# A change to a kernel

A Trainium2 kernel in raw Bass. Each change is traced through the code before it is run; then its result is given, and at the end why.

## The inputs

The reference program's inputs, by name, type and shape:

~~~text
L0_attn_x: float32 [4, 1024, 512]
L0_attn_wq: float32 [512, 512]
L0_attn_wk: float32 [512, 512]
L0_attn_wv: float32 [512, 512]
L0_attn_wo: float32 [512, 512]
L0_attn_bo: float32 [512]
L0_ffn_W1: float32 [2048, 512]
L0_ffn_b1: float32 [2048]
L0_ffn_W2: float32 [512, 2048]
L0_ffn_b2: float32 [512]
L1_attn_Wq: float32 [512, 512]
L1_attn_bq: float32 [512]
L1_attn_Wk: float32 [512, 512]
L1_attn_bk: float32 [512]
L1_attn_Wv: float32 [512, 512]
L1_attn_bv: float32 [512]
L1_attn_Wo: float32 [512, 512]
L1_attn_bo: float32 [512]
L1_ffn_W0: float32 [2048, 512]
L1_ffn_bias0: float32 [2048]
L1_ffn_W1: float32 [512, 2048]
L1_ffn_bias1: float32 [512]
~~~

## The kernel

This version passes the check below. Parts that the changes do not touch are left out, as marked.

~~~python
from contextlib import ExitStack
from dataclasses import dataclass
from dataclasses import dataclass
import numpy as np
import concourse.bass as bass
from concourse import mybir
F32 = mybir.dt.float32
F32R = mybir.dt.float32r
F16 = mybir.dt.float16
BF16 = mybir.dt.bfloat16
ALU = mybir.AluOpType
ACT = mybir.ActivationFunctionType
AX = mybir.AxisListType
P = 128
BATCH, SEQ, D, HID = 4, 1024, 512, 2048
HEADS = 16
HD = D // HEADS
KT = D // P
HT = HID // P
CH = 512
NCH = BATCH * SEQ // CH
CT = CH // P
GROUPS = D // P
HPG = P // HD
# ... lines 25 to 33 left out
class Phase(ExitStack):
# ... lines 35 to 37 left out
    def semaphore(self, name, start=0, by=None):
        handle = self.nc.alloc_semaphore(name=name)
        self.semaphores.append(handle)
        if start:
            (by or self.nc.gpsimd).sem_inc(handle, start)
        return handle
# ... lines 44 to 47 left out
def f32(ap):
    return ap.bitcast(F32)
# ... lines 50 to 54 left out
    def load(sp, first=0, last=len(jobs)):
        for n, (src, _, _) in list(enumerate(jobs))[first:last]:
# ... lines 57 to 60 left out
        for n, (_, hi, _) in enumerate(jobs):
            act.wait_ge(loaded[n % slots], 16 * (n // slots + 1))
            act.activation(hi, stage[:, n % slots, :], ACT.Copy).then_inc(hi_done, 1)
    def split_lo(dve, first=0, last=len(jobs)):
        for n, (_, hi, lo) in list(enumerate(jobs))[first:last]:
# ... lines 66 to 76 left out
def build_constants(nc, ctx):
    ident = ctx.enter_context(nc.sbuf_tensor("ident", [P, P], F32))
# ... lines 79 to 89 left out
class Scores:
# ... lines 91 to 112 left out
    def reduce_rows(self, dve, bank, junk, c, tile, g):
# ... lines 114 to 117 left out
        return dve.tensor_tensor_reduce(view(junk[:, 0:n]), bank, view(self.causal[:, SEQ - n:SEQ]), 1.0, FLOOR,
# ... lines 119 to 121 left out
    def negate_lo(self, dve, c):
        return dve.scalar_tensor_tensor(out=self.negmax[:, c, 1, :], in0=self.rowmax[:, c, :], scalar=-1.0,
# ... lines 124 to 130 stand in the diff
    PIECES, LENGTH = 12, 690
    STEP = (KT * HID - LENGTH) // (PIECES - 1)
    assert STEP * (PIECES - 1) + LENGTH == KT * HID and LENGTH >= STEP
    with Phase(nc) as ctx:
        sb = lambda n, s, d: ctx.enter_context(nc.sbuf_tensor(n, s, d))
        sem = ctx.semaphore
        w_hi = sb("p1_w_hi", [P, 3, KT, D], F32R)
        w_lo = sb("p1_w_lo", [P, 3, KT, D], F32R)
        xs = sb("p1_x", [P, KT, CH], F32)
        xT_hi = sb("p1_xT_hi", [P, 2, KT, CH], F32R)
        xT_lo = sb("p1_xT_lo", [P, 2, KT, CH], F32R)
# ... lines 142 to 149 left out
        jobs = [job for n, w in enumerate((wq, wk, wv)) for job in halves(w, w_hi[:, n, :, :], w_lo[:, n, :, :])]
        load_w, split_hi, split_lo, w_done, n_w = split_loader(nc, ctx, "p1_w", stage, jobs)
        const_done = sem("p1_const_done")
# ... lines 153 to 155 left out
        xt_lo = sem("p1_xt_lo")
        proj = sem("p1_proj")
# ... lines 158 to 163 stand in the diff
        w_max_turned, bound_step = sem("p1_w_max_turned"), sem("p1_bound_step")
        first_qk = [sem(f"p1_first_qk{u}") for u in range(2)]
# ... lines 166 to 168 left out
        x_v = x_t.rearrange("b (k p) (c t) -> b c p k t", p=P, c=2)
        raw_v = [w.rearrange("r n -> (r n)") for w in ffn_w]
        ENTRIES = [(0, t, g) for t in range(CT) for g in range(HPG)] + [(1, t, g) for t in range(CT) for g in range(HPG)]
# ... lines 172 to 184 left out
        with nc.Block() as block:
# ... lines 186 to 217 left out
            def _(sp):
# ... lines 219 to 222 left out
                def stores(b, u, last=False):
                    i = 0
                    for c in range(2):
# ... lines 226 to 233 left out
                        for t in range(CT):
# ... lines 235 to 237 left out
                            sp.dma_start(dst_v, v_out[:, t, :].rearrange("p (g e) -> p g e", g=GROUPS)).then_inc(v_stored[t], 16)
# ... lines 239 to 244 left out
                def all_stored(b):
                    for k in range(4):
                        sp.wait_ge(qk_stored[k], 1 + 64 * (b + 1))
                    for t in range(CT):
                        sp.wait_ge(v_stored[t], 1 + 32 * (b + 1))
                stores(0, None)
                all_stored(0)
                stores(1, 0)
                first.load_v(sp, v_dram, 0, 0, first_v)
                stores(2, 1)
# ... lines 255 to 260 stand in the diff
                sp.wait_ge(max_loaded, 16 * 2)
            @block.tensor
            def _(pe):
                pe.sem_inc(proj, 2 * OUTS)
                def scores(k):
                    c, tile, g = ENTRIES[k]
                    if k == 0:
                        pe.wait_ge(bound_step, 1)
                        for n in range(2):
                            mm = pe.transpose(psum[:, 0, n * P:(n + 1) * P], w_max_cols[:, n, :], ident[:, :])
                        mm.then_inc(w_max_turned, 1)
                        pe.wait_ge(first_qk[0], 16 * QK_LOADS)
                        pe.wait_ge(const_done, CONSTS)
# ... lines 274 to 281 left out
                    for k0 in range(0, n, keys):
                        bank = psum[:, k % 2 if c == 0 else k0 // keys, 0:keys]
                        mm = pe.matmul(bank, first.qst[0][0:3 * HD, c, g, tile * P:(tile + 1) * P],
                                       first.kst[0][0:3 * HD, g, k0:k0 + keys], start=True, stop=True)
                    mm.then_inc(s_ready, 1)
                def body(b, last):
                    for c in range(2):
                        pe.wait_ge(xt_lo, 8 * b + 4 * c + 4)
                        for o in range(OUTS):
# ... lines 291 to 299 left out
                            for kt in range(KT):
                                for part in range(3):
                                    xp = (xT_hi, xT_lo, xT_hi)[part]
# ... lines 303 to 309 left out
                                    mm = pe.matmul(bank, lhsT, rhs, start=(n == 0), stop=(n == 3 * KT - 1))
# ... lines 311 to 411 left out
class Projection:
    wo: object
    bo: object
    w_hi: object
    w_lo: object
    bias: object
# ... lines 418 to 423 stand in the diff
    x1: object
    xT_hi: object = None
    xT_lo: object = None
    def tile(self, pe, bank, o_hi, o_lo, t):
        tok = slice(t * P, (t + 1) * P)
# ... lines 429 to 435 stand in the diff
    KD = 3 * HD
    STEPS = [([(0, 0)], "seseeseeeeseevo"), ([(0, 1), (0, 3)], "sesessevo"),
# ... lines 438 to 441 left out
    N_STEPS = len(STEPS)
    HALF_ENDS = [3, N_STEPS]
    ST_PER_UNIT = HPG * N_STEPS
    first_query = lambda c, j: max(0, P * j - CH * c)
    def blocks_of(n):
        out = []
        for at, (c, j) in enumerate(STEPS[n][0]):
# ... lines 449 to 455 left out
    with Phase(nc) as ctx:
        sb = lambda n, s, d: ctx.enter_context(nc.sbuf_tensor(n, s, d))
        sem = ctx.semaphore
        kst, qst, vs, max_rows, bound = first.kst, first.qst, first.vs, first.max_rows, first.bound
        probs = sb("p2_probs", [P, 2, HPG, CH], F32)
        ones = sb("p2_ones", [P, HD], F32)
# ... lines 462 to 470 left out
        TERN_STEPS = 7
# ... lines 472 to 477 left out
        const_done = sem("p2_const_done")
# ... lines 479 to 486 left out
        st_ready = sem("p2_st_ready")
# ... lines 488 to 496 left out
        o_stored = after.o_stored
        w_stage = tmp[0:2]
        o_stage = [vs[0][:, :, :].rearrange("p t e -> p (t e)"), tmp[2]]
        bias_stage = first.causal[:, 0:D]
        FIRST_TERN_DONE = TERN_STEPS * (NU - 2) + TERN_STEPS
        w_loaded, oo_loaded = sem("p2_w_loaded"), sem("p2_oo_loaded")
# ... lines 503 to 508 stand in the diff
        BEHIND = 5
        ROUND = SHORT[:BEHIND] + [(0, 1, None, None)] + SHORT[BEHIND:] + LONG[:BEHIND] + [(1, 0, None, None)] + LONG[BEHIND:]
# ... lines 511 to 551 left out
        ENTRY_AT = [sum(entries_in(order) for _, order in STEPS[:n]) for n in range(N_STEPS + 1)]
        assert ENTRY_AT[N_STEPS] == PER_ROUND
        PARTS = 4
        AFTER = [HALF_ENDS[c] % N_STEPS for c in range(2)]
        FROM = [ENTRY_AT[n] + entries_in(STEPS[n][1].split("o")[0]) for n in AFTER]
# ... lines 557 to 565 left out
        with nc.Block() as block:
            @block.gpsimd
            def _(pool):
# ... lines 569 to 576 left out
                def ternarize(i, n, last):
                    w, out = raw[n], eighth(tern[:, n, :].rearrange("p (k n) -> p k n", k=n_rows[n]), n, i)
                    before = TERN_STEPS * (2 * i + n)
# ... lines 580 to 583 left out
                    pool.wait_ge(tern_step, before + 2)
                    pool.sem_inc(passed, 1)
                    pool.tensor_tensor(out, tiles(above[n], n), tiles(below[n], n), ALU.subtract).then_inc(tern_step, 1)
                    pool.wait_ge(tern_step, before + 3)
                    pool.sem_inc(passed, 1)
                    pool.tensor_tensor(tiles(below[n], n), tiles(w, n), f32(out), ALU.mult).then_inc(tern_step, 1)
                    pool.wait_ge(tern_step, before + 4)
# ... lines 591 to 593 left out
                def fold_kept(i, n, fold):
                    half = TW >> fold + 1
                    dst = below[n][:, 0:half] if half > KEPT else kept[:, n, bass.ds(i, 1), :].rearrange("p o k -> p (o k)")
# ... lines 597 to 604 stand in the diff
                    for s in range(2):
                        for n in range(N_STEPS):
                            if last and s == 1 and n == 0:
                                pool.wait_ge(s_used, S_RING + PER_ROUND * (NU - 1))
# ... lines 609 to 611 left out
                            for g in range(HPG):
                                for at, (c, j, q0, col) in enumerate(diagonal(n)):
                                    blk = probs[:, n % 2, g, col:col + P]
                                    if at == 0:
                                        pool.wait_ge(p_ready, 2 + 2 * ST_PER_UNIT * i + ST_PER_UNIT * s + HPG * n + g + 1)
                                        pool.sem_inc(passed, 1)
                                    pool.affine_select(out=blk, in_=blk, compare_op=ALU.is_ge, fill=0.0, base=0,
# ... lines 619 to 623 left out
            def _(sp):
# ... lines 625 to 633 left out
                def store(u, c):
                    sp.wait_ge(o_normed, 1 + 2 * u + c + 1)
                    sp.dma_start(o_dram[u, :, c * CH:(c + 1) * CH], o_out[:, c, :]).then_inc(o_stored[c], 16)
                def load_projection():
# ... lines 638 to 641 left out
                    sp.wait_ge(v_done, N_STEPS * (NU - 1))
                    for k in range(2):
                        src = o_dram[2 * k:2 * k + 2, :, 0:CH].rearrange("g p t -> p g t")
                        sp.dma_start(o_stage[k].rearrange("p (g t) -> p g t", t=CH), src).then_inc(oo_loaded, 16)
# ... lines 646 to 653 stand in the diff
                        u = 2 * i + s
                        end = last and s == 1
# ... lines 656 to 660 left out
                        if not last:
                            for c in range(2):
                                sp.wait_ge(p_ready, 2 + ST_PER_UNIT * u + HPG * (N_STEPS if c else HALF_ENDS[0] + CT))
# ... lines 664 to 666 left out
                        else:
                            sp.wait_ge(lo_done, 2)
                            sp.dma_start(after.o_in, o_dram[0:GROUPS, :, CH:2 * CH].rearrange("g p t -> p g t")).then_inc(next_loaded, 16)
# ... lines 670 to 676 left out
            def _(pe):
                def before(u, s, kind, n):
# ... lines 679 to 691 left out
                def score_entry(banks, e, u, s):
# ... lines 693 to 702 left out
                    for half, (bank, free, value) in enumerate(banks):
# ... lines 704 to 706 left out
                        mm = pe.matmul(psum[:, bank, 0:keys], qst[slot][0:KD, c, g, tile * P:(tile + 1) * P],
                                       kst[slot][0:KD, g, k0:k0 + keys], start=True, stop=True)
                    mm.then_inc(s_ready, 1)
                def scores_T(u, s, n, g):
# ... lines 711 to 716 left out
                    for c, j, q0, col in blocks_of(n):
                        mm = pe.matmul(psum[:, bank, col:col + CH - q0], kst[s][0:KD + 2, g, j * P:(j + 1) * P],
                                       qst[s][0:KD + 2, c, g, q0:CH], start=True, stop=True)
                    mm.then_inc(st_ready, 1)
                def with_v(u, s, n):
# ... lines 722 to 726 left out
                    pe.wait_ge(p_ready, 2 + ST_PER_UNIT * u + HPG * (n + 1))
                    if diagonal(n):
                        pe.wait_ge(p_masked, 2 * PER_UNIT * u + masks_to(n))
                    for c, j, q0, col in blocks_of(n):
                        for g in range(HPG):
                            mm = pe.matmul(O_BANK[g * HD:(g + 1) * HD, q0:CH], vs[s][:, j, g * HD:(g + 1) * HD],
                                           probs[:, n % 2, g, col:col + CH - q0], start=(n == half_at), stop=(n + 1 in HALF_ENDS))
# ... lines 734 to 741 stand in the diff
                        for g in range(HPG):
                            mm = pe.matmul(SUM_BANK[g * HD:(g + 1) * HD, q0:CH], ones[:, :],
                                           probs[:, n % 2, g, col:col + CH - q0], start=(n == half_at), stop=(n + 1 in HALF_ENDS))
                    mm.then_inc(ones_done, 1)
                def entry(u, s, k, end):
                    if not end:
# ... lines 748 to 750 left out
                        score_entry(before(u, s, "e", k), e, u, s)
                    elif k == turned(1):
                        score_entry(before(u, s, "e", k), LAST_ROUND, u, s)
                def step_in_order(u, s, n, end, behind=None):
                    head, k = 0, ENTRY_AT[n]
                    for what in STEPS[n][1]:
# ... lines 757 to 762 left out
                        elif behind and what == "v":
                            with_v(*behind)
# ... lines 765 to 770 stand in the diff
                    for n, step in enumerate(steps[:2 * N_STEPS]):
                        if n + 1 < len(steps):
# ... lines 773 to 778 left out
                pe.wait_ge(const_done, 2)
                pe.wait_ge(lo_done, 5)
                pe.wait_ge(p_ready, 2 + ST_PER_UNIT * NU)
                pe.wait_ge(s_used, S_RING + PER_ROUND * (NU - 1) + 1)
# ... lines 783 to 785 left out
            def _(act):
                act.sem_inc(p_ready, 2)
                act.sem_inc(o_read, 1)
                def evacuate(u, c):
                    act.wait_ge(v_done, N_STEPS * u + HALF_ENDS[c])
                    act.wait_ge(o_normed, 1 + 2 * u + c)
                    act.activation(o_raw[:, :], O_BANK, ACT.Copy).then_inc(o_read, 1)
                def exponentials(u, s, n):
                    col = first_column(n)
                    act.wait_ge(ones_done, N_STEPS * u + n + 1)
                    for g in range(HPG):
                        st = HPG * n + g
# ... lines 798 to 805 stand in the diff
                    for n, (u, s, step) in enumerate(steps[:2 * N_STEPS]):
                        if n + 1 < len(steps):
                            exponentials(*steps[n + 1])
# ... lines 809 to 814 stand in the diff
                    ahead, c, tile, g = e
                    unit = u + ahead
                    dve.wait_ge(s_ready, at + 1)
                    if tile is None:
                        dve.wait_ge(max_loaded[c], 1 + MAX_LOADS * unit)
                        dve.tensor_copy(max_rows[:, c, :], psum[0:2 * PER_UNIT, banks[0], 0:P]).then_inc(s_used, 1)
# ... lines 821 to 885 left out
                def body(i, last):
                    for s in range(2):
# ... lines 888 to 895 left out
                        entries(u, s, TO[1], FROM[0])
                        normalize_between(u, 0, u, s, FROM[0])
# ... lines 898 to 901 left out
                                normalize(u, 1, part)
                        else:
# ... lines 904 to 909 stand in the diff
        self.psum, self.first, self.size, self.turns = psum, first, size, per_iter // size
        self.filled = [ctx.semaphore(f"{name}_filled{k}", 1 + len(range(k, before, size)), nc.vector) for k in range(size)]
        self.freed = [ctx.semaphore(f"{name}_freed{k}", 1, nc.tensor) for k in range(size)]
    def bank(self, m):
        return self.psum[:, self.first + m % self.size, :]
    def wait_free(self, pe, it, m):
        self.wait_freed(pe, m % self.size, it * self.turns + m // self.size)
    def wait_full(self, eng, it, m):
        self.wait_filled(eng, m % self.size, it * self.turns + m // self.size + 1)
    def wait_filled(self, eng, bank, n):
        eng.wait_ge(self.filled[bank], 1 + n)
    def wait_freed(self, eng, bank, n):
        eng.wait_ge(self.freed[bank], 1 + n)
    def fill(self, ins, m):
        return ins.then_inc(self.filled[m % self.size], 1)
    def free(self, ins, m):
        return ins.then_inc(self.freed[m % self.size], 1)
def partials(pe, bank, terms):
    for n, (lhsT, rhs) in enumerate(terms):
        mm = pe.matmul(bank, lhsT, rhs, start=(n == 0), stop=(n == len(terms) - 1))
    return mm
class LayerNorm:
    FROM = 2 * CT
    def __init__(self, nc, ctx, name):
        sem = lambda k: ctx.semaphore(f"{name}_{k}")
# ... lines 935 to 939 left out
        self.summed, self.got_stats, self.got_mean = sem("summed"), sem("got_stats"), sem("got_mean")
# ... lines 941 to 954 left out
    def find_statistics(self, dve, n, src):
        for t in range(CT):
            self.statistics_of(dve, n, t, src)
        self.aggregate(dve, n)
    def statistics_of(self, dve, n, t, src):
        dve.wait_ge(self.summed, self.FROM + n * CT + t + 1)
        dve.bn_stats(self.stats[:, t, :], src(t)).then_inc(self.got_stats, 1)
    def aggregate(self, dve, n):
        dve.wait_ge(self.got_stats, n * CT + CT)
        dve.sem_inc(self.passed, 1)
        for t in range(CT):
            dve.bn_aggr(self.meanvar[:, t, :], self.stats[:, t, :]).then_inc(self.got_mean, 1)
    def normalize_tiles(self, dve, n, src, dst):
        dve.wait_ge(self.got_rstd, n + 1)
        for t in range(CT):
            dve.tensor_scalar(dst(t), src(t), self.meanvar[:, t, 0:1], self.rstd[:, t:t + 1],
                              ALU.subtract, ALU.mult).then_inc(self.normed, 1)
def rows(vec):
    return vec.rearrange("(o n) -> o n", o=1).to_broadcast([P, vec.shape[0]])
def phase_out0(nc, psum, ident, x, o_dram, x1_dram, tern, kept, alpha, got, ffn0_b1, b1c):
    NT = tern.shape[2]
    PIECES = 4
# ... lines 977 to 984 stand in the diff
        squares = sb("p3_squares", [P, NT // PIECES], F16)
        counts = sb("p3_counts", [P, 2, PIECES], F32)
        totals = sb("p3_totals", [P, 4], F32)
        per_count = sb("p3_per_count", [P, 4], F32)
        ln = LayerNorm(nc, ctx, "p3_ln")
        banks = Banks(nc, ctx, "p3_bank", psum, 0, 8, 2 * CT, before=CT)
# ... lines 991 to 997 stand in the diff
        turned, xt_hi, xt_lo = sem("p3_turned"), sem("p3_xt_hi"), sem("p3_xt_lo")
        stored = got.x1_stored
        x_v = x.rearrange("b (c t p) d -> b c p t d", c=2, p=P)
        def load_o(eng, b, c):
            src = o_dram[bass.ds(4 * b, GROUPS), :, c * CH:(c + 1) * CH].rearrange("g p t -> p g t")
            eng.dma_start(o_in[c], src).then_inc(o_loaded[c], 16)
        def later_batches(eng, body):
            with eng.Fori(0, BATCH - 2) as b:
                body(b, False)
            body(BATCH - 2, True)
        with nc.Block() as block:
            @block.sync
            def _(sp):
# ... lines 1011 to 1013 left out
                def body(b, last):
                    for c in range(2):
                        if not last:
                            sp.wait_ge(ln.summed, ln.FROM + 8 * b + 4 * c + 4)
                            sp.dma_start(xs[:, c, :, :], x_v[b + 1, c]).then_inc(x_loaded[c], 16)
                        elif c == 0:
                            sp.wait_ge(o_lo_done, 2 * BATCH)
                            sp.wait_ge(stored[0], 1 + 16 * b)
                            sp.dma_start(got.x1, x1_dram[0].rearrange("(t p) d -> p t d", p=P)).then_inc(next_loaded, 16)
                        sp.wait_ge(ln.normed, 8 * b + 4 * c + 4)
# ... lines 1024 to 1029 stand in the diff
                def body(b, last):
                    for c in range(2):
                        ln.pool_part(pool, 2 * b + c)
                batches(pool, body)
            @block.scalar
            def _(act):
                def count(n, q):
                    part = f32(tern[:, n, q * NT // PIECES:(q + 1) * NT // PIECES])
# ... lines 1038 to 1050 stand in the diff
                        banks.wait_filled(act, CT * c + CT - 1, b + 1)
                        act.activation(o_hi[c], o_in[c], ACT.Copy).then_inc(o_hi_done, 1)
                        if not last:
                            act.wait_ge(o_lo_done, 2 * b + c + 3)
                            load_o(act, b + 2, c)
# ... lines 1056 to 1058 left out
                later_batches(act, body)
                for k in range(KT):
                    act.wait_ge(turned, k + 1)
# ... lines 1062 to 1078 stand in the diff
                        for t in range(CT):
                            m = CT * c + t
                            pe.wait_ge(ln.summed, ln.FROM + 8 * b + m + 1)
                            banks.fill(got.tile(pe, banks.bank(m), o_hi[c], o_lo[c], t), m)
                later_batches(pe, body)
                pe.wait_ge(next_loaded, 16)
                for k in range(KT):
                    pe.wait_ge(ln.summed, ln.FROM + 8 * (BATCH - 1) + k + 1)
                    for t in range(CT):
                        mm = pe.transpose(psum[:, k, t * P:(t + 1) * P], got.x1[:, t, k * P:(k + 1) * P], ident[:, :])
                    mm.then_inc(turned, 1)
# ... lines 1090 to 1115 stand in the diff
                            next_x()
                        ln.normalize_tiles(dve, 2 * b + c, tile, tile)
                def next_x():
                    dve.wait_ge(counted, 2 * PIECES)
                    dve.tensor_reduce(totals[:, 2:4], counts[:, :, :], AX.X, ALU.add).then_inc(reduced, 1)
                    for k in range(KT):
                        dve.wait_ge(xt_hi, k + 1)
                        dve.tensor_tensor(got.xT_lo[:, k, :], psum[:, k, :], f32(got.xT_hi[:, k, :]), ALU.subtract).then_inc(xt_lo, 1)
# ... lines 1124 to 1129 left out
                dve.tensor_tensor(alpha[:, :], psum[:, 0, 0:2], per_count[:, 2:4], ALU.mult).then_inc(alpha_step, 1)
def phase_ffn0(nc, psum, ident, tern, kept, alpha, b1c, b2, got, x1_dram, y_dram, y_stored, after):
# ... lines 1132 to 1138 stand in the diff
        xT_lo = [got.xT_lo, sb("p4_xT_lo", [P, KT, CH], F32R)[:, :, :]]
        BL = 32
        pieces, turned = got.x1.rearrange("p t d -> p (t d)"), after.x1
# ... lines 1142 to 1144 left out
        ys = after.ys[:, 1, :].rearrange("p (t d) -> p t d", t=CT)
        max_cols = sb("p4_max_cols", [P, P], F32)
# ... lines 1147 to 1153 stand in the diff
        bias_loaded, x_loaded, cleared = sem("p4_bias_loaded"), sem("p4_x_loaded"), sem("p4_cleared")
        x_turned = sem("p4_x_turned")
        xt_hi, xt_lo = sem("p4_xt_hi", KT, nc.vector), sem("p4_xt_lo", 2 + KT, nc.tensor)
# ... lines 1157 to 1163 left out
        with nc.Block() as block:
            @block.sync
            def _(sp):
                sp.dma_start(b2r[:, :], rows(b2)).then_inc(bias_loaded, 16)
                for c in range(2):
                    sp.wait_ge(got.x1_stored[c], 1 + 16 * BATCH)
# ... lines 1170 to 1206 left out
            def _(act):
# ... lines 1208 to 1211 left out
                def body(b, last):
                    for c in range(2):
                        for t in range(HT):
# ... lines 1215 to 1223 left out
                            H.wait_freed(act, m % 2, HT * b + m // 2 + 1)
                            act.activation(h_hi[:, t % 2, :], h[:, t % 2, :], ACT.Copy).then_inc(hh_done, 1)
                            if HT // 2 < t <= HT // 2 + KT and not (c and last):
                                x_hi(b + c, 1 - c, t - HT // 2 - 1)
                            if t == HT // 4 and not last:
                                act.wait_ge(w_loaded[c], 16 * b + 16)
                                act.activation(w_half(after.w_hi, b, c), w_stage[:, c, :], ACT.Copy).then_inc(w_hi_done, 1)
                batches(act, body)
            @block.tensor
            def _(pe):
                def hidden(b, c, t):
                    if t == 0:
# ... lines 1236 to 1244 stand in the diff
                        for a in range(CT):
                            m = CT * c + a
                            if t == 0:
                                Y.wait_free(pe, b, m)
                            tok = slice(a * P, (a + 1) * P)
                            for part, src in enumerate((h_hi, h_lo)):
                                mm = pe.matmul(Y.bank(m), src[:, t % 2, tok], tern2[:, t, :], start=(t == 0 and part == 0),
                                               stop=(t == HT - 1 and part == 1))
                            if t == HT - 1:
                                Y.fill(mm, m)
                        if t < HT - 1:
                            mm.then_inc(h_used, 1)
# ... lines 1257 to 1342 left out
    def hidden(self, pe, bank, c, t):
        return partials(pe, bank, [(w[k][:, t * P:(t + 1) * P], self.xT[:, c, k, :]) for k in range(KT) for w in (self.w0_hi, self.w0_lo)])
def phase_linear_attention(nc, psum, ident, got, y_dram, y_stored, x1_dram, wo, bq, bk, bv, bo, decay_row, decay_col, residual, x3_dram, after):
    TT = SEQ // P
    EXT = P + HPG
    with Phase(nc) as ctx:
        sb = lambda n, s, d: ctx.enter_context(nc.sbuf_tensor(n, s, d))
        sem = ctx.semaphore
# ... lines 1351 to 1354 left out
        w_hi = [got.w_hi[:, n, :, :] for n in range(3)] + [wo_hi]
        w_lo = [got.w_lo[:, n, :, :] for n in range(3)] + [wo_lo]
        ys, x1, quant = got.ys, got.x1, got.quant
# ... lines 1358 to 1369 left out
        bias = sb("p5_bias", [P, 3, D], F32)
# ... lines 1371 to 1376 left out
        A = Banks(nc, ctx, "p5_abank", psum, 0, 4, 4 + 2 * TT + 4 * KT)
# ... lines 1378 to 1393 left out
        x2_biased, next_loaded = sem("p5_x2_biased"), sem("p5_next_loaded")
# ... lines 1395 to 1405 left out
        tok = lambda t: slice(t * P, (t + 1) * P)
        by_tile = lambda ap: ap.rearrange("p (t d) -> p t d", t=CT)
        tiles = lambda ap: ap.rearrange("(t p) d -> p t d", p=P)
        chunk = lambda ap, c: ap[:, CT * c:CT * c + CT, :]
# ... lines 1410 to 1413 left out
        with nc.Block() as block:
# ... lines 1415 to 1646 left out
            def _(dve):
# ... lines 1648 to 1678 left out
                def body(b, last):
# ... lines 1680 to 1721 left out
                    for t in range(TT):
# ... lines 1723 to 1731 left out
                        for half in range(2):
                            for g in range(2):
# ... lines 1734 to 1736 left out
                                ins = dve.tensor_tensor(heads(o_tok[:, t, at:at + P]), heads(halves[half][:, g, 0:P]),
# ... lines 1738 to 1762 left out
def phase_ffn1(nc, psum, b1, got, x3_dram, out):
    with Phase(nc) as ctx:
        sb = lambda n, s, d: ctx.enter_context(nc.sbuf_tensor(n, s, d))
        sem = ctx.semaphore
# ... lines 1767 to 1781 left out
        ln = LayerNorm(nc, ctx, "p6_ln")
        H = Banks(nc, ctx, "p6_hbank", psum, 0, 2, 2 * HT, before=1)
        h_done, h_used = sem("p6_h_done", 2, nc.tensor), sem("p6_h_used", 1)
        Y = Banks(nc, ctx, "p6_ybank", psum, 4, CT, 2 * CT)
# ... lines 1786 to 1793 left out
        stored = sem("p6_stored", 1, nc.vector)
        with nc.Block() as block:
# ... lines 1796 to 1863 left out
            def _(pe):
                def hidden(b, c, t):
                    if t == 0:
                        pe.wait_ge(x_ready, KT * (2 * b + c))
                    m = HT * c + t
                    H.wait_free(pe, b, m)
                    H.fill(got.hidden(pe, H.bank(m), c, t), m)
                def body(b, last):
                    def to_y(c, t):
# ... lines 1873 to 1875 left out
                        for a in range(CT):
# ... lines 1877 to 1879 left out
                            for part, w in enumerate((w1_hi, w1_lo)):
                                mm = pe.matmul(Y.bank(m), h[:, t % 2, a * P:(a + 1) * P], w(t), start=(t == 0 and part == 0),
# ... lines 1882 to 1939 left out
def same_place(nc, stack, one, other, side="left"):
    with ExitStack() as alone:
        first = alone.enter_context(nc.sbuf_tensor(*one, side=side))
    return first, stack.enter_context(nc.sbuf_tensor(*other, side=side))
def build_program(nc, x, x_t, l0_wq, l0_wk, l0_wv, l0_wo, l0_bo, f0_w1, f0_b1, f0_w2, f0_b2,
# ... lines 1945 to 1947 left out
    q_dram = nc.dram_tensor("q_parts", [groups, 2, P, SEQ], F32)
    k_dram = nc.dram_tensor("k_parts", [groups, 2, P, SEQ], F32)
    v_dram = nc.dram_tensor("v_rows", [groups, SEQ, P], F32)
    o_dram = nc.dram_tensor("attention_out", [groups, P, SEQ], F32)
    x1_dram = nc.dram_tensor("x1", [NCH, CH, D], F32)
# ... lines 1953 to 1955 left out
    with Phase(nc) as ctx:
        psum = ctx.enter_context(nc.psum_tensor("psum", [P, 8, CH], F32))
        y_stored = ctx.semaphore("y_stored", 1, nc.sync)
        handed = ctx.enter_context(ExitStack())
        ident = build_constants(nc, ctx)
        few = lambda n, s: ctx.enter_context(nc.sbuf_tensor(n, s, F32, side="right"))
        alpha, b1c, b0c = few("alpha", [P, 2]), few("ffn0_b1", [P, HT]), few("ffn1_b0", [P, HT])
        ident16 = ctx.enter_context(nc.sbuf_tensor("ident16", [P, P], F16, side="right"))
        few("level", [P, (nc.sbuf_top - nc.sbuf_base) % LINE // 4])
        with ExitStack() as layer0:
            sb = lambda n, s, d: layer0.enter_context(nc.sbuf_tensor(n, s, d))
            ffn_w = (f0_w1, f0_w2)
# ... lines 1968 to 1992 stand in the diff
            longer.close()
            far = lambda n, s, d: handed.enter_context(nc.sbuf_tensor(n, s, d, side="right"))
            w_hi = far("la_w_hi", [P, 3, KT, D], F32R)
            raw_lo, w_lo = same_place(nc, handed, ("ffn1_w0_raw", [P, 3, HID], F32), ("la_w_lo", [P, 3, KT, D], F32R), "right")
            ys, w0_3 = same_place(nc, handed, ("la_y", [P, 2, CT * D], F32), ("ffn1_w0_3", [P, 2, HID], F32R), "right")
            after = Handover(l1_wqkv, w_hi, w_lo, ys, far("la_x1", [P, CT * D], F32), far("la_quant", [P, 3], F32))
            phase_ffn0(nc, psum, ident, tern, kept, alpha, b1c, f0_b2, projection, x1_dram, y_dram, y_stored, after)
        sb = lambda n, s, d: ctx.enter_context(nc.sbuf_tensor(n, s, d))
        x2, w1_first = same_place(nc, ctx, ("la_x2", [P, SEQ // P, D], F32), ("ffn1_w1_first", [P, 2, LastLayer.FIRST, D], F32R))
        x3_first, xT, shared_rows = sb("ffn1_x3", [P, CT * D], F32), sb("ffn1_xT", [P, 2, KT, CH], F32R), sb("ffn1_rows", [P, SEQ // P, D], F32)
        w0_tiles = [[w[:, k, :, :].rearrange("p k n -> p (k n)") for k in range(3)] + [w0_3[:, n, :]] for n, w in enumerate((after.w_hi, after.w_lo))]
        w0_raw = [raw_lo[:, k, :] for k in range(3)] + [after.ys[:, 1, :]]
        last = LastLayer(f1_w0, f1_w1, f1_b0, *w0_tiles, w1_first[:, 0, :, :], w1_first[:, 1, :, :], w0_raw, x2[:, LastLayer.FIRST:, :], x2,
                         [x3_first[:, :], after.x1[:, :]], xT, shared_rows, b0c[:, :], ident16, [ctx.semaphore(f"x3_stored{c}", 1, nc.sync) for c in range(2)])
# ... lines 2007 to 2035 left out
~~~

## The check

Each version is built for the chip and then run in the instruction-level simulator with its race detector on. The run must end, and the outputs must be finite and agree with the reference within bounds. A version can fail by a data race, a semaphore race, a deadlock, NaN or inf, wrong values, a read of memory that it has not written, or a refusal by the build. The simulator fills memory that was never written with NaN and refuses most reads of bytes that still belong to an earlier tile.

## Change 1, to the kernel above

~~~diff
--- before.py
+++ after.py
@@ -124,7 +124,7 @@
                                         in1=f32(self.negmax[:, c, 0, :]), op0=ALU.mult, op1=ALU.subtract)
     def turn(self, pe, bank, c, ident):
         return pe.transpose(bank, f32(self.negmax[:, c, :, :]).rearrange("p a n -> p (a n)"), ident[:, :])
-def phase_qkv0(nc, psum, ident, x_t, wq, wk, wv, q_dram, k_dram, v_dram, ffn_w, first, qk_stored, v_stored):
+def phase_qkv0(nc, psum, ident, x_t, wq, wk, wv, q_dram, k_dram, v_dram, ffn_w, first):
     OUTS = 2 * GROUPS + CT
     PER_UNIT = HPG * CT
     QK_LOADS = 12
@@ -158,6 +158,8 @@
         qk_hi = sem("p1_qk_hi")
         qk_lo = sem("p1_qk_lo", 8, nc.tensor)
         v_copied = sem("p1_v_copied")
+        qk_stored = [sem(f"p1_qk_stored{k}", 1, nc.scalar) for k in range(4)]
+        v_stored = [sem(f"p1_v_stored{t}", 1, nc.scalar) for t in range(CT)]
         raw_loaded = [sem(f"p1_raw_loaded{n}") for n in range(2)]
         passed = sem("p1_passed")
         piece_done = sem("p1_piece_done", 2)
@@ -255,6 +257,7 @@
                 sp.wait_ge(piece_done, 2 + 2 * PIECES)
                 first.load_v(sp, v_dram, 1, 1, first_v)
                 stores(3, None, True)
+                all_stored(3)
                 for u in range(2):
                     sp.wait_ge(first_qk[u], 16 * QK_LOADS)
                 sp.wait_ge(first_v, 16 * 2)
@@ -418,6 +421,8 @@
     ones: object
     o_hi: object
     o_lo: object
+    next_hi: object
+    next_lo: object
     o_in: object
     o_stored: object
     x1_stored: object
@@ -429,7 +434,10 @@
         return partials(pe, bank, [(self.ones, self.bias)] + [
             (o[:, k, tok], w[:, k, :]) for k in range(KT)
             for o, w in ((o_hi, self.w_hi), (o_lo, self.w_hi), (o_hi, self.w_lo))])
-def phase_attention(nc, psum, ident, q_dram, k_dram, v_dram, o_dram, ffn_w, first, qkv_stored, tern, kept, tmp, after):
+    def hidden(self, pe, bank, xT_hi, xT_lo, tern1, t):
+        w = tern1.rearrange("p (k n) -> p k n", k=KT)
+        return partials(pe, bank, [(w[:, k, t * P:(t + 1) * P], xp[:, k, :]) for k in range(KT) for xp in (xT_hi, xT_lo)])
+def phase_attention(nc, psum, ident, q_dram, k_dram, v_dram, o_dram, ffn_w, first, tern, kept, tmp, after):
     NU = BATCH * GROUPS
     DOWN = SEQ // P
     PER_UNIT = HPG * CT
@@ -503,6 +511,7 @@
         bias_cleared, bias_loaded = sem("p2_bias_cleared"), sem("p2_bias_loaded")
         hi_done, lo_done = sem("p2_hi_done"), sem("p2_lo_done")
         next_loaded = sem("p2_next_loaded")
+        next_hi, next_lo = sem("p2_next_hi"), sem("p2_next_lo")
         O_BANK, SUM_BANK = psum[:, 6, :], psum[:, 7, :]
         SHORT = [(1, 0, t, g) for t in range(CT) for g in range(HPG)]
         LONG = [(1, 1, t, g) for t in range(CT) for g in range(HPG)]
@@ -597,8 +606,6 @@
                     pool.wait_ge(tern_step, TERN_STEPS * (2 * i + n) + 4 + fold)
                     pool.sem_inc(passed, 1)
                     pool.tensor_tensor(dst, below[n][:, 0:half], below[n][:, half:2 * half], ALU.add).then_inc(tern_step, 1)
-                for stored, value in qkv_stored:
-                    pool.wait_ge(stored, value)
                 for n in range(2):
                     load_raw(0, n)
                 def body(i, last):
@@ -646,8 +653,6 @@
                     sp.wait_ge(bias_cleared, 1)
                     for row in (0, HD):
                         sp.dma_start(bias_stage[row:row + 1, :], after.bo.rearrange("(o n) -> o n", o=1)).then_inc(bias_loaded, 16)
-                for stored, value in qkv_stored:
-                    sp.wait_ge(stored, value)
                 load_max(0, 1, turned(1))
                 def body(i, last):
                     for s in range(2):
@@ -734,8 +739,6 @@
                     mm.then_inc(v_done, 1)
                 def with_ones(u, s, n):
                     half_at = 0 if n < HALF_ENDS[0] else HALF_ENDS[0]
-                    if isinstance(u, int) and n == 0:
-                        pe.wait_ge(const_done, 1)
                     if n == half_at:
                         pe.wait_ge(sum_read, 2 * u + blocks_of(n)[0][0] + 1)
                     for c, j, q0, col in blocks_of(n):
@@ -765,6 +768,7 @@
                         elif behind and what == "o":
                             with_ones(*behind)
                 pe.sem_inc(ones_done, 2)
+                pe.wait_ge(const_done, 1)
                 step_in_order(0, 0, 0, False)
                 def body(i, last):
                     steps = pair_steps(i, last)
@@ -798,8 +802,6 @@
                         act.wait_ge(st_ready, ST_PER_UNIT * u + st + 1)
                         act.activation(probs[:, n % 2, g, col:CH], psum[:, banks_of(s, "s", st)[0], col:CH], ACT.Exp,
                                        scale=SM_SCALE).then_inc(p_ready, 1)
-                for stored, value in qkv_stored:
-                    act.wait_ge(stored, value)
                 exponentials(0, 0, 0)
                 def body(i, last):
                     steps = pair_steps(i, last)
@@ -809,6 +811,10 @@
                         if step + 1 in HALF_ENDS:
                             evacuate(u, HALF_ENDS.index(step + 1))
                 half(act, body)
+                act.wait_ge(next_loaded, 16)
+                act.wait_ge(st_ready, ST_PER_UNIT * NU)
+                for k in range(GROUPS):
+                    act.activation(after.next_hi[:, k, :], after.o_in[:, k, :], ACT.Copy).then_inc(next_hi, 1)
             @block.vector
             def _(dve):
                 def maximum(at, banks, e, u):
@@ -904,6 +910,9 @@
                             entries(u + 1, 1 - s, 0, FROM[1])
                             normalize_between(u, 1, u + 1, 1 - s, FROM[1])
                 half(dve, body)
+                for k in range(GROUPS):
+                    dve.wait_ge(next_hi, k + 1)
+                    dve.tensor_tensor(after.next_lo[:, k, :], after.o_in[:, k, :], f32(after.next_hi[:, k, :]), ALU.subtract).then_inc(next_lo, 1)
 class Banks:
     def __init__(self, nc, ctx, name, psum, first, size, per_iter, before=0):
         assert per_iter % size == 0
@@ -977,8 +986,7 @@
     with Phase(nc) as ctx:
         sb = lambda n, s, d: ctx.enter_context(nc.sbuf_tensor(n, s, d))
         sem = ctx.semaphore
-        o_hi = [got.o_hi, sb("p3_o_hi", [P, GROUPS, CH], F32R)[:, :, :]]
-        o_lo = [got.o_lo, sb("p3_o_lo", [P, GROUPS, CH], F32R)[:, :, :]]
+        o_hi, o_lo = [got.o_hi, got.next_hi], [got.o_lo, got.next_lo]
         o_in = [sb("p3_o", [P, GROUPS, CH], F32)[:, :, :], got.o_in]
         xs = sb("p3_x", [P, 2, CT, D], F32)
         x1 = sb("p3_x1", [P, 2, CT, D], F32)
@@ -991,7 +999,6 @@
         b1_loaded, next_loaded = sem("p3_b1_loaded"), sem("p3_next_loaded")
         o_loaded = [sem("p3_o_loaded0", 16, nc.scalar), sem("p3_o_loaded1", 16, nc.scalar)]
         x_loaded = [sem(f"p3_x_loaded{c}") for c in range(2)]
-        first_hi, first_lo = sem("p3_first_hi"), sem("p3_first_lo")
         o_hi_done, o_lo_done = sem("p3_o_hi_done", 2, nc.vector), sem("p3_o_lo_done", 2, nc.tensor)
         counted, reduced, alpha_step = sem("p3_counted"), sem("p3_reduced"), sem("p3_alpha_step")
         summed_up = sem("p3_summed_up")
@@ -1024,6 +1031,7 @@
                         sp.dma_start(x1_dram[2 * b + c].rearrange("(t p) d -> p t d", p=P), x1[:, c, :, :]).then_inc(stored[c], 16)
                 batches(sp, body)
                 sp.wait_ge(b1_loaded, 16)
+                sp.wait_ge(stored[0], 1 + 16 * BATCH)
             @block.gpsimd
             def _(pool):
                 ln.setup(pool)
@@ -1038,13 +1046,10 @@
                     if n + q > 0:
                         act.wait_ge(counted, PIECES * n + q)
                     act.activation(squares[:, :], part, ACT.Square, accum_out=counts[:, n, q:q + 1]).then_inc(counted, 1)
-                for k in range(GROUPS):
-                    act.activation(o_hi[1][:, k, :], o_in[1][:, k, :], ACT.Copy).then_inc(first_hi, 1)
                 for c in range(2):
                     act.wait_ge(got.o_stored[c], 1 + 16 * BATCH * GROUPS)
-                load_o(act, 1, 0)
-                act.wait_ge(first_lo, GROUPS)
-                load_o(act, 1, 1)
+                for c in range(2):
+                    load_o(act, 1, c)
                 def body(b, last):
                     for c in range(2):
                         act.wait_ge(o_loaded[c], 16 * b + 32)
@@ -1062,17 +1067,8 @@
                     act.activation(got.xT_hi[:, k, :], psum[:, k, :], ACT.Copy).then_inc(xt_hi, 1)
             @block.tensor
             def _(pe):
-                tok = lambda t: slice(t * P, (t + 1) * P)
-                for k in range(GROUPS):
-                    pe.wait_ge(first_lo, k + 1)
-                    for t in range(CT):
-                        m = CT + t
-                        if k == 0:
-                            pe.matmul(banks.bank(m), got.ones, got.bias, start=True, stop=False)
-                        for n, (o, w) in enumerate(((o_hi, got.w_hi), (o_lo, got.w_hi), (o_hi, got.w_lo))):
-                            mm = pe.matmul(banks.bank(m), o[1][:, k, tok(t)], w[:, k, :], start=False, stop=(k == GROUPS - 1 and n == 2))
-                        if k == GROUPS - 1:
-                            banks.fill(mm, m)
+                for t in range(CT):
+                    banks.fill(got.tile(pe, banks.bank(CT + t), o_hi[1], o_lo[1], t), CT + t)
                 def body(b, last):
                     for c in range(2):
                         pe.wait_ge(o_lo_done, 2 * b + c + 3)
@@ -1090,26 +1086,33 @@
                 pe.wait_ge(reduced, 2)
                 pe.wait_ge(xt_lo, 1)
                 pe.matmul(psum[:, 0, 0:4], f32(got.ones), totals[:, :], start=True, stop=True).then_inc(summed_up, 1)
+                pe.wait_ge(xt_lo, KT)
+                pe.wait_ge(ln.summed, ln.FROM + 8 * BATCH)
+                got.hidden(pe, psum[:, CT, :], got.xT_hi, got.xT_lo, tern[:, 0, :], 0)
+                for _ in range(18):
+                    pe.transpose(psum[:, 6, 0:P], ident[:, :], ident[:, :])
             @block.vector
             def _(dve):
                 def o_split(b, c):
                     dve.wait_ge(o_hi_done, 2 * b + c + 1)
                     dve.tensor_tensor(o_lo[c], o_in[c], f32(o_hi[c]), ALU.subtract).then_inc(o_lo_done, 1)
                 dve.sem_inc(ln.summed, ln.FROM)
-                for k in range(GROUPS):
-                    dve.wait_ge(first_hi, k + 1)
-                    dve.tensor_tensor(o_lo[1][:, k, :], o_in[1][:, k, :], f32(o_hi[1][:, k, :]), ALU.subtract).then_inc(first_lo, 1)
                 dve.tensor_reduce(totals[:, 0:2], kept[:, :, :, :].rearrange("p n i k -> p n (i k)"), AX.X, ALU.add).then_inc(reduced, 1)
                 def body(b, last):
                     for c in range(2):
                         dve.wait_ge(x_loaded[c], 16 * b + 16)
                         dve.wait_ge(stored[c], 1 + 16 * b)
+                        tile = lambda t: x1[:, c, t, :]
                         for t in range(CT):
                             m = CT * c + t
                             banks.wait_full(dve, b, m)
                             dve.tensor_tensor(x1[:, c, t, :], banks.bank(m), xs[:, c, t, :], ALU.add).then_inc(ln.summed, 1)
-                        tile = lambda t: x1[:, c, t, :]
-                        ln.find_statistics(dve, 2 * b + c, tile)
+                            if last and c == 1:
+                                ln.statistics_of(dve, 2 * b + c, t, tile)
+                        if last and c == 1:
+                            ln.aggregate(dve, 2 * b + c)
+                        else:
+                            ln.find_statistics(dve, 2 * b + c, tile)
                         if not last:
                             o_split(b + 1, c)
                         elif c == 1:
@@ -1132,7 +1135,6 @@
     with Phase(nc) as ctx:
         sb = lambda n, s, d: ctx.enter_context(nc.sbuf_tensor(n, s, d))
         sem = ctx.semaphore
-        tern1 = tern[:, 0, :].rearrange("p (k n) -> p k n", k=KT)
         tern2 = tern[:, 1, :].rearrange("p (k n) -> p k n", k=HT)
         b2r = sb("p4_b2", [P, D], F32)
         xT_hi = [got.xT_hi, sb("p4_xT_hi", [P, KT, CH], F32R)[:, :, :]]
@@ -1147,7 +1149,7 @@
         w_stage = kept.rearrange("p n i k -> p n (i k)")
         y_abs = sb("p4_y_abs", [P, CT + 2], F32)
         Y = Banks(nc, ctx, "p4_ybank", psum, 0, CT, 2 * CT)
-        H = Banks(nc, ctx, "p4_hbank", psum, 4, 2, 2 * HT)
+        H = Banks(nc, ctx, "p4_hbank", psum, 4, 2, 2 * HT, before=1)
         max_bank = psum[:, 6, 0:P]
         passed = sem("p4_passed")
         next_loaded = sem("p4_next_loaded")
@@ -1236,9 +1238,7 @@
                         pe.wait_ge(xt_lo, 2 + 8 * b + 4 * c + 4)
                     m = HT * c + t
                     H.wait_free(pe, b, m)
-                    H.fill(partials(pe, H.bank(m), [
-                        (tern1[:, k, t * P:(t + 1) * P], xp[c][:, k, :]) for k in range(KT) for xp in (xT_hi, xT_lo)]), m)
-                hidden(0, 0, 0)
+                    H.fill(got.hidden(pe, H.bank(m), xT_hi[c], xT_lo[c], tern[:, 0, :], t), m)
                 def body(b, last):
                     def to_y(c, t):
                         pe.wait_ge(hl_done, 2 + 2 * HT * b + HT * c + t + 1)
@@ -1968,25 +1968,23 @@
             longer, scores = ExitStack(), ExitStack()
             far = lambda n, s, d, stack=scores: stack.enter_context(nc.sbuf_tensor(n, s, d, side="right"))
             kst0, qst0 = far("kst0", [P, HPG, SEQ], F32R, longer), far("qst0", [P, 2, HPG, CH], F32R, longer)
-            kst1, qst1 = far("kst1", [P, HPG, SEQ], F32R), far("qst1", [P, 2, HPG, CH], F32R)
+            kst1, qst1 = far("kst1", [P, HPG, SEQ], F32R, longer), far("qst1", [P, 2, HPG, CH], F32R)
             first = Scores([kst0, kst1], [qst0, qst1], [far(f"v{k}", [P, SEQ // P, P], F32) for k in range(2)],
                            far("junk", [P, 2, SEQ], BF16), far("rowmax", [P, 2, HPG * CT], F32), far("negmax", [P, 2, 2, HPG * CT], F32R),
                            far("max_rows", [2 * HPG * CT, 2, P], F32), far("causal", [P, SEQ], F32), far("bound", [P, 2, 3], F32))
-            qk_stored = [ctx.semaphore(f"qk_stored{k}", 1, nc.scalar) for k in range(4)]
-            v_stored = [ctx.semaphore(f"v_stored{t}", 1, nc.scalar) for t in range(CT)]
-            phase_qkv0(nc, psum, ident, x_t, l0_wq, l0_wk, l0_wv, q_dram, k_dram, v_dram, ffn_w, first, qk_stored, v_stored)
-            qkv_stored = [(s, 1 + 64 * BATCH) for s in qk_stored] + [(s, 1 + 32 * BATCH) for s in v_stored]
+            phase_qkv0(nc, psum, ident, x_t, l0_wq, l0_wk, l0_wv, q_dram, k_dram, v_dram, ffn_w, first)
             tern = sb("tern", [P, 2, KT * HID], F32R)
             kept = sb("kept", [P, 2, 8, KT * HID // 64], F32)
             pieces = sb("pieces", [P, 2, SEQ], F32)
             bias, ones = sb("out0_bias", [P, D], F32R), sb("out0_ones", [P, D], F32R)
             more = scores.enter_context(nc.sbuf_tensor("more", [P, 4, SEQ], F32))
             tmp = [pieces[:, k, :] for k in range(2)] + [more[:, k, :] for k in range(4)]
-            w_parts = kst0[:, :, :].rearrange("p (a h) t -> p a (h t)", a=2).rearrange("p a (k n) -> p a k n", k=KT)
+            in_two = lambda kst: kst[:, :, :].rearrange("p (a h) t -> p a (h t)", a=2).rearrange("p a (k n) -> p a k n", k=KT)
+            w_parts, next_o = in_two(kst0), in_two(kst1)
             chunk = pieces[:, :, :].rearrange("p a (g t) -> p (a g) t", t=CH)
             projection = Projection(l0_wo, l0_bo, w_parts[:, 0, :, :], w_parts[:, 1, :, :], bias[:, :], ones[:, 0:P], qst0[:, 0, :, :], qst0[:, 1, :, :],
-                                    chunk, [ctx.semaphore(f"o_stored{c}", 1, nc.sync) for c in range(2)], [ctx.semaphore(f"x1_stored{c}", 1, nc.sync) for c in range(2)], chunk)
-            phase_attention(nc, psum, ident, q_dram, k_dram, v_dram, o_dram, ffn_w, first, qkv_stored, tern, kept, tmp, projection)
+                                    next_o[:, 0, :, :], next_o[:, 1, :, :], chunk, [ctx.semaphore(f"o_stored{c}", 1, nc.sync) for c in range(2)], [ctx.semaphore(f"x1_stored{c}", 1, nc.sync) for c in range(2)], chunk)
+            phase_attention(nc, psum, ident, q_dram, k_dram, v_dram, o_dram, ffn_w, first, tern, kept, tmp, projection)
             scores.close()
             projection.xT_hi, projection.xT_lo = [sb(f"ffn0_xT_{n}", [P, KT, CH], F32R)[:, :, :] for n in ("hi", "lo")]
             phase_out0(nc, psum, ident, x, o_dram, x1_dram, tern, kept, alpha, projection, f0_b1, b1c)
~~~

### Trace

1. The hunks in order.
 - phase_qkv0: `qk_stored` (4) and `v_stored` (4) become phase semaphores with start 1 by `nc.scalar`. SP gains `all_stored(3)`.
 - Projection: fields `next_hi`, `next_lo` and method `hidden`.
 - phase_attention: new semaphores `next_hi`, `next_lo`. The `qkv_stored` waits leave Pool, SP and ACT. PE's `const_done` wait moves ahead of the first step. ACT and DVE get tails that split `o_in` into `next_hi`/`next_lo`.
 - phase_out0: `o_hi[1]`, `o_lo[1]` are now `got.next_*`. The first split, `first_hi` and `first_lo` go. PE fills banks 4 to 7 with `got.tile`. SP waits `stored[0]` at the end. The PE tail computes one hidden tile into bank 4 and 18 transposes into bank 6. Statistics of the last chunk are interleaved.
 - phase_ffn0: `H` gets `before=1`, and `hidden(0, 0, 0)` goes.
 - build_program: `kst1` moves to `longer`, and `next_o` is a view of it.

2. Stored semaphores. The removed waits were `1 + 64 * BATCH` = 257 and `1 + 32 * BATCH` = 129. `all_stored(3)` waits 1+64*4 = 257 and 1+32*4 = 129 on the same eight. It follows `stores(3, None, True)` on the SP queue, so there is no cycle. Each value is the sum of all increments, start included, so no subset meets it. The DRAM loads of attention come in a later block, after SP has passed these waits. The DMA page of the Trainium skill says data has landed only at the full count, and the full count is what is awaited. This closes, and no DMA increment is left when the phase gives the semaphores back.

3. `const_done`. PE now waits 1 before `step_in_order(0, 0, 0, False)`. With `behind=None` that step issues only scores and entries, so the wait is merely earlier. Could its producer depend on that step? The producer is among lines left out. It sets a constant `ones`, and nothing printed ties it to a PE result. Every later `with_ones` follows this wait on PE.

4. Views. `kst1` is [128, 4, 1024]. `in_two` gives [128, 2, 4, 512], so `next_o[:, 0]` and `[:, 1]` are [128, 4, 512], the shape of `o_in` with GROUPS = 4. The constructor passes wo, bo, w_hi, w_lo, bias, ones, o_hi, o_lo, next_hi, next_lo, o_in, o_stored, x1_stored, x1, which is the field order.

5. Is `kst1` still read when ACT writes `next_hi`? Its readers are `scores_T` (kst[s]) and `score_entry` (kst[slot]). ACT waits `st_ready >= ST_PER_UNIT * NU`, the count after the last `scores_T` of the last unit (s = 1). Matmuls complete in program order, as the TensorE page states, so earlier score matmuls are done too. In the end unit `entry` issues only `LAST_ROUND` at `turned(1)`. With `end` set, nothing scores a further unit; its definition is left out, but the index `turned(1)` is the place of a `(…, None, None)` turn, which reads `negmax`. Loads into kst for another unit stand under `if not last`. The suspicion closes on the `st_ready` wait.

6. Is `o_in` loaded? `next_loaded` gets 16 from the SP branch after `lo_done >= 2`. That `else` is at the level of `s`; if it ran for both s, two loads would count 32 and a wait of 16 would be too early. Lines 664 to 666 are left out. `load_projection` has no printed call, and which arm the `else` belongs to is unprovable here. ACT then does four Copies, and DVE waits `next_hi >= k + 1` for each k before subtracting. DVE thus inherits both the load and the PE reads through ACT. SP's load does not wait on this tail, so no cycle appears. Operands are SBUF only, and F32R is viewed as F32 as in the removed code.

7. Phase_out0 start. PE runs `got.tile` into banks 4 to 7 with no wait on `next_lo`. Is the last DVE subtraction done? The order is the block boundary. The same boundary already carries `alpha`, written last by DVE in phase_out0, and `xT_lo`, for which phase_ffn0 starts its semaphore full (`2 + KT`). ACT's load of `o_in[1]` over the just-split data rests on the same boundary, in place of the removed `first_lo` wait. Counts: filled[4..7] start at 1, PE adds 1, and DVE's `wait_full(0, m)` wants 2. ACT's `wait_filled(7, 1)` wants 2 before overwriting `o_hi[1]`. `o_lo[1]` follows `o_hi_done`. Good.

8. Statistics. In the last chunk n = 7. `statistics_of` at t waits FROM+28+t+1, which the add of tile t (m = 4+t, b = 3) has just supplied: FROM+24+4+t+1. No later increment is needed. `aggregate` still waits got_stats 32 and issues one `passed`. The old stats were consumed before `normalize_tiles` of n = 6 through `got_rstd`. Totals are unchanged.

9. PE tail. `xt_lo >= KT` gives all of `xT_hi` and `xT_lo`. `ln.summed >= FROM + 32` is its final total, so DVE has read banks 4 and 6. DVE issues the xt_lo loop in `next_x`, which needs `xt_hi` from `turned`; PE signalled that earlier, so nothing waits in a ring. DVE's remaining read is bank 0, apart from bank 4 and bank 6. `hidden` indexes `tern[:, 0, :]` as [128, 4, 2048] at columns 0 to 127; `tern` was written in attention. The 18 transposes are F32 ident into F32 PSUM; nothing reads them, and `max_bank` is rewritten later.

10. Phase_ffn0. `H` with size 2, before 1: filled[0] starts at 1+len(range(0,1,2)) = 2, filled[1] at 1. The first reader of m = 0 wants 2 and finds it; m = 1 wants PE's fill. `freed` starts at 1, so m = 2 still waits 2 on bank 4. H bank 0 is psum 4, which is `psum[:, CT, :]`. The dropped `xt_lo` wait was 6, equal to its start. The product order in `hidden` is as before.

11. Space and lifetimes. On the right side kst0, qst0, kst1 are entered in `longer` before qst1 in `scores`, so closing `scores` first is last-in first-out. Phase_out0 keeps 16384 bytes more of kst1 and drops two buffers of 8192, so it is even.

12. Moved buffers. `p3_x1` now sits 16 KiB lower: after o (8K) and xs (16K), c=0 at offset 24K to 32K and c=1 at 32K to 40K. Could phase_ffn0 overwrite a store still in flight? Its left buffers begin b2 2K, xT 8K, xT 8K, then unseen ones reach into the twenties. The added `sp.wait_ge(stored[0], 1 + 16 * BATCH)`, 65, covers c=0. The c=1 store is not awaited in the phase. Phase_ffn0's SP waits both `x1_stored[c]`, and its later loads follow that. Right-side `la_x1` may overlap c=1; it is `turned`, whose name and the x loads suggest writing after them. The lines are left out, so this stays a small possible race.

13. Weighing: no certain fault is found. The riskiest new access is ACT writing `kst1`, closed by `act.wait_ge(st_ready, ST_PER_UNIT * NU)`. The leftovers are the in-flight c=1 store, a possible data race, and the unseen `else` of SP. The forecast is a pass.

Verdict before the run: it passes the check (chance of passing: 80 in 100).

### Result

The version passed the check.

## Why change 1 passed

A near version failed with a data race:

~~~text
RaceCondition: Single-core race (core 0)
WRITE(p4_y_abs) without proper synchronization with prior op READ(p3_x1) that updates x1_stored0 to 65, but this WRITE only waited on x1_stored0 >= 49 since its last clear or decrement (32 increments before that are not counted). The prior op is SDMA packets on HWDGE queue of SP (qSPDynamicHW) engines 0,1,2,3,4,5,6,7,8,9,10,11,12,13,14,15 (#429 on engine 0).
[cut]
~~~

From that version to this one:

~~~diff
--- before.py
+++ after.py
@@ -1032,4 +1032,5 @@
                 batches(sp, body)
                 sp.wait_ge(b1_loaded, 16)
+                sp.wait_ge(stored[0], 1 + 16 * BATCH)
             @block.gpsimd
             def _(pool):
~~~

The change most easily breaks where the left side of SBUF is reused. Dropping `p3_o_hi` and `p3_o_lo` (4·512·4 = 8192 bytes each) moves `p3_x1` down by 16 KiB. Counting from the first printed buffer of the phase, `p3_o` takes 0 to 8K, `p3_x` 8K to 24K, and `x1` half c=0 takes 24K to 32K. In the kernel before, that half stood at 40K to 48K and `xs` covered 24K to 40K.

The near version's message names the pair: a write of `p4_y_abs` against the read of `p3_x1` by the last c=0 store, which raises `x1_stored0` to 65 = 1 + 16·4. The writer had waited only for 49 = 1 + 16·3, the value in `dve.wait_ge(stored[c], 1 + 16 * b)` at b = 3. Likely `y_abs` is written by DVE; its writer is not printed.

`sp.wait_ge(stored[0], 1 + 16 * BATCH)` makes SP wait for 65 before its part of the phase ends, so the next phase starts after that read. The DMA page supplies the rule: only the full count shows that a DMA has finished. Before the change the offset held `xs`, likely the protection there. The pass does not test a chip.

The trace in hindsight. The forecast was right. Step 12 decided it: it put c=0 of `p3_x1` at "24K to 32K", asked whether phase_ffn0 could write over a store in flight, and closed c=0 with the added wait for 65. The near run confirms that overlap.

Steps 3, 5, 6 and 12 lean on left-out lines: the producer of `const_done`, the place of `turned(1)`, the arm before SP's `else`, and the offsets in phase_ffn0. Step 7 rests on the block boundary, whose code is not printed. The pass settles for the checker both leftovers of step 13, the c=1 store and the `else`; neither was reported as a race.

To carry over. When a change removes buffers from a phase, recompute where the remaining ones land, and check that each DMA still reading a moved buffer reaches its full count before the next phase's tensors reuse those bytes.
